# A change to a kernel

A Trainium2 kernel in raw Bass. Each change is traced through the code before it is run; then its result is given, and at the end why.

## The inputs

From the reference program:

~~~python
kernel_name = 'mk_seq_postln_d1_jaxref_r8_26aad3'
_drawn_inputs = setup_inputs
def setup_inputs(seed: int=0):
    np.random.seed(seed)
    _w = jnp.asarray
    def _L0_attn_setup():
        import jax, jax.numpy as jnp
        import numpy as np
        import math
        NUM_HEADS = 8
        D_HEAD = 128
        DEPTH = 1
        LAMBDA_INIT = 0.8 - 0.6 * math.exp(-0.3 * DEPTH)
        EPS = 1e-05
        key = jax.random.key(seed)
        ks = jax.random.split(key, 10)
        B, N, D = (2, 256, 128)
        s = 0.02
        return {'X': jax.random.normal(ks[0], (B, N, D), jnp.float32), 'Wq': jax.random.normal(ks[1], (2 * D_HEAD * NUM_HEADS, D), jnp.float32) * s, 'Wk': jax.random.normal(ks[2], (2 * D_HEAD * NUM_HEADS, D), jnp.float32) * s, 'Wv': jax.random.normal(ks[3], (2 * D_HEAD * NUM_HEADS, D), jnp.float32) * s, 'Wo': jax.random.normal(ks[4], (D, 2 * D_HEAD * NUM_HEADS), jnp.float32) * s, 'lambda_q1': jax.random.normal(ks[5], (NUM_HEADS, D_HEAD), jnp.float32) * 0.1, 'lambda_k1': jax.random.normal(ks[6], (NUM_HEADS, D_HEAD), jnp.float32) * 0.1, 'lambda_q2': jax.random.normal(ks[7], (NUM_HEADS, D_HEAD), jnp.float32) * 0.1, 'lambda_k2': jax.random.normal(ks[8], (NUM_HEADS, D_HEAD), jnp.float32) * 0.1, 'rms_scale': jnp.ones((2 * D_HEAD,), jnp.float32)}
    _L0_attn_in = _L0_attn_setup()
    def _L0_ffn_setup():
        import jax, jax.numpy as jnp
        import numpy as np
        NUM_EXPERTS = 8
        EXPERT_CAPACITY = 2.0
        key = jax.random.key(seed)
        k1, k2, k3, k4 = jax.random.split(key, 4)
        B, T, C, H, E = (4, 512, 128, 512, NUM_EXPERTS)
        x = jax.random.normal(k1, (B, T, C), jnp.float32)
        gate_w = jax.random.normal(k2, (C, E), jnp.float32) * 0.02
        w1 = jax.random.normal(k3, (E, C, H), jnp.float32) * 0.02
        w2 = jax.random.normal(k4, (E, H, C), jnp.float32) * 0.02
        return {'x': x, 'gate_w': gate_w, 'w1': w1, 'w2': w2}
    _L0_ffn_in = _L0_ffn_setup()
    _d = {'L0_attn_X': _L0_attn_in['X'], 'L0_attn_Wq': _L0_attn_in['Wq'], 'L0_attn_Wk': _L0_attn_in['Wk'], 'L0_attn_Wv': _L0_attn_in['Wv'], 'L0_attn_Wo': _L0_attn_in['Wo'], 'L0_attn_lambda_q1': _L0_attn_in['lambda_q1'], 'L0_attn_lambda_k1': _L0_attn_in['lambda_k1'], 'L0_attn_lambda_q2': _L0_attn_in['lambda_q2'], 'L0_attn_lambda_k2': _L0_attn_in['lambda_k2'], 'L0_attn_rms_scale': _L0_attn_in['rms_scale'], 'L0_ffn_gate_w': _L0_ffn_in['gate_w'], 'L0_ffn_w1': _L0_ffn_in['w1'], 'L0_ffn_w2': _L0_ffn_in['w2']}
    _x0 = _d['L0_attn_X']
    _d['L0_attn_X'] = jax.random.normal(jax.random.fold_in(jax.random.key(seed), 1), (2, 1024, 128), dtype=_x0.dtype)
    del _x0
    return _d
def setup_inputs(seed=0):
    import zlib
    import numpy as np
    out = dict(_drawn_inputs(seed))
    spreads = {'L0_attn_rms_scale': (1.0, 0.2)}
    factors = {'L0_attn_lambda_k2': 3.025, 'L0_ffn_gate_w': 5.373, 'L0_ffn_w1': 4.805, 'L0_ffn_w2': 4.739}
    for name, (base, spread) in spreads.items():
        noise = np.random.default_rng([zlib.crc32(name.encode()), seed]).standard_normal(out[name].shape)
        drawn = base * np.exp(spread * noise) if base else spread * noise
        out[name] = jnp.asarray(drawn.astype(out[name].dtype))
    for name, factor in factors.items():
        out[name] = (out[name] * factor).astype(out[name].dtype)
    return out
~~~

## The kernel

This version passes the check below. Parts that the changes do not touch are left out, as marked.

~~~python
import concourse.bass as bass
from concourse import mybir
from contextlib import ExitStack
import math
F32 = mybir.dt.float32
F32R = mybir.dt.float32r
I32 = mybir.dt.int32
BF16 = mybir.dt.bfloat16
ALU = mybir.AluOpType
ACT = mybir.ActivationFunctionType
AX = mybir.AxisListType
def need(eng, sem, value):
    if value <= 0:
        return
    eng.wait_ge(sem, value)
def build(nc, X, XT, Wq, Wk, Wv, WvT, WoT, lq1, lk1, lq2, lk2, rms_scale, gate_w, w1, w2, out):
    B, N, D = X.shape
    H, DH = lq1.shape
    DV = 2 * DH
    E = gate_w.shape[1]
    F = w1.shape[2]
    P = 128
    QT = N // P
    KT = N // P
# ... lines 25 to 28 left out
    NC = 512
    NCH = N // NC
    PER = KT // GT
    RING = 16
    CAP = int(2.0 * N / E)
# ... lines 34 to 36 left out
    WWN = DV + D
    FT = F // P
    CT = CAP // P
    XW = D + E
    JOBS = B * E
    REP = P // E
# ... lines 43 to 49 stand in the diff
    LAG_T1 = 3
    LAG_T2 = 4
    LAG_U = 8
# ... lines 53 to 65 left out
    G_VOTES = [102 + 2 * lv for lv in range(LEVELS)]
# ... lines 67 to 75 left out
    with ctx:
        def sb(name, shape, dt=F32):
            return ctx.enter_context(nc.sbuf_tensor(name, shape, dt))
# ... lines 79 to 82 left out
        xres = sb("xres", [P, B * QT, D])
        xk_hi = sb("xk_hi", [P, B * KT, D], F32R)
        xk_lo = sb("xk_lo", [P, B * KT, D], F32R)
        xt_hi = sb("xt_hi", [P, B * N], F32R)
# ... lines 87 to 91 left out
        at_hi = sb("at_hi", [P, 2, KT, NC], F32R)
        at_lo = sb("at_lo", [P, 2, KT, NC], F32R)
# ... lines 94 to 113 left out
        raw_a = sb("raw_a", [P, 2 * F])
# ... lines 115 to 133 left out
        flat = prob[:, :, :, :].rearrange("p a m n -> p (a m n)")
# ... lines 135 to 137 left out
        xg0 = sb("xg0", [P, E * CT * XW])
        sq = [xg0[:, 0:N], flat[:, N:2 * N], xk_part(xk_hi, 1), xk_part(xk_lo, 1)]
        x1t = [xg0[:, 0:N], flat[:, 0:N]]
        pr_rep = [xg0[:, N:2 * N], flat[:, 2 * N:3 * N]]
        rows = [xg0[:, 0:N], flat[:, 3 * N:4 * N]]
        tie = [xg0[:, N:2 * N], attn[:, 1, :]]
        misc = [xg0[:, N:2 * N], flat[:, N:2 * N]]
        gt, eq, ec, keep, sel, lc = ([misc[b][:, n * TB:(n + 1) * TB] for b in range(B)] for n in range(6))
        vals = [xg0[:, 2 * N:2 * N + TB], flat[:, N + 6 * TB:N + 7 * TB]]
        late = [xg0[:, 0:N], flat[:, 0:N]]
        bd = [late[b][:, 0:E * TB // 2].bitcast(BF16).rearrange("p (e t) -> p e t", t=TB) for b in range(B)]
        sgn = [[late[b][:, (h + 1) * E * TB // 2:(h + 2) * E * TB // 2].bitcast(BF16).rearrange("p (e t) -> p e t", t=TB)
                for h in range(CT)] for b in range(B)]
        acc_2 = [a.rearrange("p (t d) -> p t d", d=D) for a in (attn[:, 1, :], raw_a[:, :])]
# ... lines 152 to 156 left out
        w_hi = [w_part(q_hi, at_hi, e) for e in range(E)]
        w_lo = [w_part(q_lo, at_lo, e) for e in range(E)]
        raws = [a.rearrange("p (w f c) -> p w f c", w=2, f=FT) for a in (raw_a[:, :], attn[:, 0, :])]
        g_hi, g_lo = ([t[:, 1].rearrange("p k n -> p (k n)")[:, n * FT * CAP:(n + 1) * FT * CAP].rearrange(
            "p (f c) -> p f c", c=CAP) for n in range(2)] for t in (at_hi, at_lo))
        gelu = [attn[:, 2 + n, :].rearrange("p (f c) -> p f c", c=CAP) for n in range(2)]
# ... lines 163 to 175 stand in the diff
        slot_row = sb("slot_row", [P, CAP])
        slot_neg = sb("slot_neg", [P, CT])
        slot_row_i = sb("slot_row_i", [P, CAP], I32)
        slot_col_i = sb("slot_col_i", [P, CT], I32)
        tok_j = sb("tok_j", [P, 1], I32)
        tok_0 = sb("tok_0", [P, 1])
        tok_rows = sb("tok_rows", [P, E], BF16)
        tok_c = sb("tok_c", [P, CT * E])
        idx = sb("idx", [P, B, CT, E], I32)
        red = sb("red", [P, CT, E])
        tick = sb("tick", [P, 2])
        gate_s = sb("gate_s", [D, E])
        stat = sb("stat", [P, 4, B * QT])
        ln_eps = sb("ln_eps", [P, QT])
        pr = sb("pr", [P, B, QT, E])
        pst = sb("pst", [P, 3, QT])
        cumg = sb("cumg", [P, TB], BF16)
        begun = slot_row_i[:, :].bitcast(F32)
        grp = sb("grp", [P, P])
        tri = sb("tri", [P, P])
        part = sb("part", [P, 1], I32)
# ... lines 197 to 203 stand in the diff
        hit = sb("hit", [P, 1])
        n_gt = sb("n_gt", [P, 1])
        n_eq = sb("n_eq", [P, 1])
# ... lines 207 to 210 left out
        w_dram = nc.dram_tensor("w_dram", (B, E, N), F32).ap()
        xg_dram = [nc.dram_tensor(f"xg_dram{b}", (N, XW), F32).ap() for b in range(B)]
        acc_dram = [[nc.dram_tensor(f"acc_dram{b}{n}", (N, D), F32).ap() for n in range(2)] for b in range(B)]
        ring = [ps("ring_a", [P, N]), ps("ring_b", [P, N])]
        t_ps = ps("t_ps", [P, NC])
        x_ps = ps("x_ps", [P, NC])
        u_ps = ps("u_ps", [P, NC])
        o_ps = ps("o_ps", [P, NC])
        quarter = [ring[n // 2][:, (n % 2) * NC:(n % 2 + 1) * NC] for n in range(4)]
# ... lines 220 to 226 stand in the diff
        xt_in = [sem(f"xt_in{n}") for n in range(3)]
        x_in = [sem(f"x_in{b}") for b in range(B)]
        qk_in, vo_in, lam_in_s, rms_in = sem("qk_in"), sem("vo_in"), sem("lam_in_s"), sem("rms_in")
# ... lines 230 to 250 left out
        gate_in, x1t_ready, x1t_copied, gate_ready, gate_step, gate_exp = (
            sem("gate_in"), sem("x1t_ready"), sem("x1t_copied"), sem("gate_ready"), sem("gate_step"), sem("gate_exp"))
        rows_ready, rows_copied = sem("rows_ready"), sem("rows_copied")
        topk_const, const_step, base_zero = sem("topk_const"), sem("const_step"), sem("base_zero")
        cand_ready, cnt_ready, hit_ready, votes_ready, step_ready, next_ready = (
            sem("cand_ready"), sem("cnt_ready"), sem("hit_ready"), sem("votes_ready"), sem("step_ready"),
            sem("next_ready"))
        tie_step, w_stored, vals_in = sem("tie_step"), sem("w_stored"), sem("vals_in")
        lim_ready, off_ready, pick_ready, bd_ready, tok_ready, tok_copied = (
            sem("lim_ready"), sem("off_ready"), sem("pick_ready"), sem("bd_ready"), sem("tok_ready"), sem("tok_copied"))
        cum_ready, sgn_ready, red_ready, idx_ready = (
            sem("cum_ready"), sem("sgn_ready"), sem("red_ready"), sem("idx_ready"))
# ... lines 263 to 265 left out
        scattered = [sem(f"scattered{n}") for n in range(2)]
        w_in = [sem(f"w_in{n}") for n in range(2)]
        xg_in = [sem(f"xg_in{q}") for q in range(JOBS)]
        x2_in = [[sem(f"x2_in{b}{h}") for h in range(2)] for b in range(B)]
        w_hi_done, w_split = sem("w_hi_done"), sem("w_split")
        xs_ready, xs_hi_done, xs_split, up_ready, gelu_ready = (
            sem("xs_ready"), sem("xs_hi_done"), sem("xs_split"), sem("up_ready"), sem("gelu_ready"))
        g_hi_done, g_split, down_ready, yt_copied, y_ready, y_scaled = (
            sem("g_hi_done"), sem("g_split"), sem("down_ready"), sem("yt_copied"), sem("y_ready"), sem("y_scaled"))
# ... lines 275 to 277 left out
        O_HOME = {116: quarter[0], 117: quarter[1], 118: quarter[2], 119: quarter[3],
                  120: quarter[0], 121: quarter[1], 122: quarter[2], 123: quarter[3],
                  124: u_ps, 125: t_ps, 126: x_ps, 127: o_ps}
# ... lines 281 to 283 left out
            return (u_hi2, u_lo2) if g == 30 else (u_hi[:, :], u_lo[:, :])
        def t_bank(t, half):
            return x_ps if half == 0 and t > 124 else t_ps
# ... lines 287 to 292 stand in the diff
            return (t_ps, x_ps, u_ps, o_ps)[j // 2][:, (j % 2) * D:(j % 2 + 1) * D]
        def exists(t):
            return 0 <= t < TILES
        @block.sync
        def _(sp):
# ... lines 298 to 302 left out
            def load_qk(k):
                need(sp, m_ready, k)
                sp.dma_start(wq_s[:, :, :], wq_v[k % H]).then_inc(qk_in, 16)
                sp.dma_start(wk_s[:, :, :], wk_v[k % H]).then_inc(qk_in, 16)
            def load_vo(k):
                need(sp, wp_ready, k)
                need(sp, wl_split, k)
# ... lines 310 to 312 left out
            def store_x1(b):
                sp.wait_ge(ln_done, 2 * (b + 1))
                s = slice(b * QT, (b + 1) * QT)
                sp.dma_start(xg_dram[b][:, 0:D].rearrange("(t p) d -> p t d", p=P),
                             x1[:, s, :]).then_inc(xg_stored[b], 16)
                sp.dma_start(acc_dram[b][0].rearrange("(t p) d -> p t d", p=P),
                             x1[:, s, :]).then_inc(acc_stored[b], 16)
            def store_pn(b):
                sp.wait_ge(gate_step, 6 * b + 5)
                with nc.allow_non_contiguous_dma(reason="8 numbers a token, once"):
                    sp.dma_start(xg_dram[b][:, D:XW].rearrange("(t p) e -> p t e", p=P),
                                 pr[:, b]).then_inc(pn_stored[b], 16)
            def store_rows(b):
                sp.wait_ge(rows_copied, 2 * (b + 1))
                sp.dma_start(w_dram[b], rows[b][0:P:REP, :]).then_inc(w_stored, 16)
            def load_vals(b):
                sp.wait_ge(w_stored, 16 * (b + 1))
                sp.dma_start(vals[b], w_dram[b].rearrange("r (j t) -> (r j) t", t=TB)).then_inc(vals_in, 16)
# ... lines 331 to 345 left out
            for b in range(B):
                sp.dma_start(acc_dram[b][1].rearrange("(t p) d -> p t d", p=P),
                             zero[:, :].unsqueeze(1).broadcast_to([P, QT, D])).then_inc(acc_zero, 16)
# ... lines 349 to 362 left out
            for e in range(E):
                if e == 1:
                    sp.wait_ge(t_ready, 250)
                if e > 1:
                    sp.wait_ge(w_split, 2 * (e - 1))
# ... lines 368 to 373 left out
            for b in range(B):
                for n in range(2):
                    sp.wait_ge(scattered[n], 16 * CT * len([q for q in range(E * (b + 1)) if q % 2 == n and not mixes(q)]))
                for h in range(2):
                    s = slice(h * GT, (h + 1) * GT)
                    for n in range(2):
                        dst = x1[:, b * QT:(b + 1) * QT, :] if n == 0 else acc_2[b]
                        sp.dma_start(dst[:, s, :], acc_dram[b][n].rearrange("(t p) d -> p t d", p=P)[:, s, :]).then_inc(
# ... lines 382 to 390 left out
        def _(pool):
# ... lines 392 to 399 left out
            pool.memset(ln_eps[:, :], EPS * D).then_inc(eps_ready, 1)
            pool.memset(root_d[:, :], math.sqrt(D)).then_inc(eps_ready, 1)
            pool.memset(zero[:, :], 0.0).then_inc(zero_ready, 1)
            pool.memset(base[:, :], 0).then_inc(base_zero, 1)
            pool.wait_ge(eps_ready, 3)
            pool.iota(part[:, :], pattern=[[0, 1]], base=0, channel_multiplier=1).then_inc(topk_const, 1)
            pool.iota(slot_row_i[:, :], pattern=[[1, CAP]], base=0, channel_multiplier=0).then_inc(topk_const, 1)
            pool.iota(slot_col_i[:, :], pattern=[[P, CT]], base=0, channel_multiplier=1).then_inc(topk_const, 1)
# ... lines 408 to 410 left out
            pool.affine_select(out=by_group, in_=by_group, compare_op=ALU.is_ge, fill=0.0, base=0,
                               pattern=[[-REP, E], [0, REP]], channel_multiplier=1).then_inc(topk_const, 1)
            pool.wait_ge(topk_const, 5)
            pool.affine_select(out=by_group, in_=by_group, compare_op=ALU.is_ge, fill=0.0, base=REP - 1,
                               pattern=[[REP, E], [0, REP]], channel_multiplier=-1).then_inc(topk_const, 1)
# ... lines 416 to 450 left out
            def factor(t):
# ... lines 452 to 466 left out
                if t % GT == GT - 1:
                    g4 = slice(col - GT + 1, col + 1)
                    pool.wait_ge(s1sq_ready, t + 1)
                    need(pool, var_ready, t + 1 - RING)
                    pool.tensor_tensor(es1[:, g4], s1sq[:, g4], eps_c[:, 0:1].broadcast_to([P, GT]),
                                       ALU.mult).then_inc(es1_ready, 1)
            def norm(t):
# ... lines 474 to 478 left out
                need(pool, y_added, t - 1)
# ... lines 480 to 482 left out
            def combine(t):
                need(pool, t_ready, 2 * (t - AB + 1))
# ... lines 485 to 487 left out
                pool.tensor_tensor(attn[:, t % AB, :], prob[:, t % 2, 1, :], prob[:, t % 2, 0, :],
                                   ALU.add).then_inc(attn_ready, 1)
            def where(q, k):
# ... lines 491 to 510 stand in the diff
                pool.wait_ge(w_split, 2 * e)
                for w in range(2):
                    pool.wait_ge(w_hi_done, 2 * e + w + 1)
                    pool.tensor_tensor(w_lo[e][:, w], raws[e % 2][:, w], w_hi[e][:, w].bitcast(F32),
                                       ALU.subtract).then_inc(w_split, 1)
            for G in range(TILES):
# ... lines 517 to 530 left out
                if G >= G_GATHER:
# ... lines 532 to 534 left out
                    gather_rows(n // CT, n % CT)
# ... lines 536 to 541 left out
            for n in range(2, 6):
                gather_rows(n // CT, n % CT)
# ... lines 544 to 547 left out
            for n in range(6, 8):
                gather_rows(n // CT, n % CT)
            for e in range(E // 2, E):
                w_lower(e)
                for k in range(CT):
                    gather_rows(e, k)
            pool.wait_ge(w_split, 2 * E)
            pool.iota(tok_row, pattern=[[1, N]], base=0, channel_multiplier=0).then_inc(row_ready, 1)
# ... lines 556 to 570 stand in the diff
                    ln_pows(n, h)
        @block.scalar
        def _(act):
            act.wait_ge(lam_sum, 2)
            act.activation(lam_s[:, 2:4], lam_s[:, 0:2], ACT.Exp).then_inc(lam_exp, 1)
            for c in range(NCH):
                act.wait_ge(xt_in[c], 16)
                act.activation(xt_hi[:, c * NC:(c + 1) * NC], xt_raw[0][:, c * NC:(c + 1) * NC],
                               ACT.Copy).then_inc(xt_hi_done, 1)
            def q_round(k, m, c, src):
                act.wait_ge(q_ready, q_count(k, m, c))
                act.activation(q_hi[:, k % 2, m, c * NC:(c + 1) * NC], src, ACT.Copy).then_inc(q_hi_done, 1)
            def ln_squares(n, c):
                j = (n % B) * QT + c
                act.wait_ge(ln_mean, means(n, c))
                act.activation(sq[n][:, c * D:(c + 1) * D], x1[:, j, :], ACT.Square, bias=nmean[:, j:j + 1],
                               accum_out=stat[:, 0, j:j + 1]).then_inc(ln_sq, 1)
            def wh_part(k):
                act.wait_ge(vo_in, 48 * (k + 1))
                need(act, o_ready, QT * (k - 1))
                act.activation(ww_hi[:, k % 2, 0:DV], wvt_s[:, :], ACT.Copy).then_inc(wt_hi_done, 1)
            def at_high(t, half):
                g, c = t // GT, slice((t % GT) * P, (t % GT + 1) * P)
                act.wait_ge(t_ready, 2 * t + half + 1)
                if half == 0 and t % GT == 0:
                    need(act, u_ready, g - 1)
                act.activation(at_hi[:, g % 2, half * GT:(half + 1) * GT, c],
                               t_bank(t, half)[:, :].rearrange("p (k q) -> p k q", q=P),
                               ACT.Copy).then_inc(at_hi_done, 1)
            def exponential(t, m):
                par, col = t % 2, t % RING
                act.wait_ge(negmax_ready, 2 * t + m + 1)
                need(act, attn_ready, t - 1)
                if m == 0:
                    need(act, s1sq_ready, t - RING + 1)
# ... lines 606 to 608 left out
            def scale(t):
                par = t % 2
                act.wait_ge(coef_ready, t + 1)
                act.activation(prob[:, par, 1, :], prob[:, par, 1, :], ACT.Copy,
                               scale=coef[:, par:par + 1]).then_inc(scaled_ready, 1)
            def u_high(g):
                act.wait_ge(u_ready, g + 1)
                need(act, o_ready, GT * (g if g < 30 else g - 1))
                act.activation(u_parts(g)[0], (u_ps if g < 31 else o_ps)[:, :], ACT.Copy).then_inc(u_hi_done, 1)
            def out_square(t):
                par = t % 2
                act.wait_ge(o_ready, t + 1)
                need(act, var_ready, t - 1)
                need(act, ssq_ready, t - 1)
                act.activation(osq[:, par, :], o_bank(t)[:, 0:DV], ACT.Square,
                               accum_out=ssq[:, par:par + 1]).then_inc(ssq_ready, 1)
            def x1t_copy(b, h):
                act.wait_ge(x1t_ready, 2 * b + h + 1)
                act.activation(x1t[b][:, h * NC:(h + 1) * NC], half_ps[b][h][:, :], ACT.Copy).then_inc(x1t_copied, 1)
# ... lines 628 to 639 stand in the diff
                    if w == 0:
                        act.wait_ge(w_in[e % 2], 32 * (e // 2 + 1))
                        if e == E // 2:
                            act.wait_ge(u_ready, 31)
                    act.activation(w_hi[e][:, w], raws[e % 2][:, w], ACT.Copy).then_inc(w_hi_done, 1)
            def xs_round(q):
# ... lines 646 to 657 stand in the diff
                    xs_round(q + 1)
                if q < JOBS:
                    f = slice(2 * half, 2 * half + 2)
                    src = up_ps[half].rearrange("p (f c) -> p f c", c=CAP)
                    act.wait_ge(up_ready, n + 1)
                    need(act, g_split, n - 3)
                    act.activation(gelu[q % 2][:, f, :], src, ACT.Gelu).then_inc(gelu_ready, 1)
                    need(act, down_ready, q - 1)
                    act.activation(g_hi[q % 2][:, f, :], src, ACT.Gelu).then_inc(g_hi_done, 1)
            for c in range(NCH):
                for m in range(2):
                    q_round(0, m, c, (x_ps, t_ps, u_ps, o_ps)[2 * c + m][:, :])
            for G in range(TILES):
                k, s = (G - 1) // QT, (G - 1) % QT
                if G == 1:
                    for c in range(NCH):
                        act.wait_ge(xt_in[2], 16)
                        act.activation(xt_hi[:, N + c * NC:N + (c + 1) * NC], xt_raw[1][:, c * NC:(c + 1) * NC],
                                       ACT.Copy).then_inc(xt_hi_done, 1)
# ... lines 677 to 680 left out
                if s in X_Q and k + 1 < STEPS and G > 0:
                    q_round(k + 1, *X_Q[s], x_ps[:, :])
# ... lines 683 to 712 left out
            scale(127)
# ... lines 714 to 737 left out
            ffn(0)
            x1t_copy(1, 0)
            x1t_copy(1, 1)
            w_round(4)
            ffn(1)
# ... lines 743 to 759 stand in the diff
            for c in range(QT):
                ln_squares(3, c)
        @block.vector
        def _(dve):
            own = grp[:, :].rearrange("p (e j) -> p e j", j=REP)[:, :, 0]
# ... lines 765 to 774 left out
            dve.tensor_scalar(tok_j[:, :], part[:, :], REP - 1, TB.bit_length() - 1, ALU.bitwise_and,
                              ALU.logical_shift_left).then_inc(const_step, 1)
            dve.tensor_scalar(jtab[:, 0:1], part[:, :], 3, LB * (LEVELS - 1), ALU.bitwise_and,
                              ALU.logical_shift_left).then_inc(const_step, 1)
            for lv in range(1, LEVELS):
                dve.tensor_scalar(jtab[:, lv:lv + 1], part[:, :], REP - 1, LB * (LEVELS - 1 - lv), ALU.bitwise_and,
                                  ALU.logical_shift_left).then_inc(const_step, 1)
            dve.wait_ge(const_step, 3)
            dve.tensor_scalar(tok_0[:, :], tok_j[:, :], 1.0, TB / 2.0, ALU.mult, ALU.add).then_inc(const_step, 1)
# ... lines 784 to 816 left out
            def at_low(t, half):
                g = t // GT
                c, k = slice((t % GT) * P, (t % GT + 1) * P), slice(half * GT, (half + 1) * GT)
                dve.wait_ge(at_hi_done, 2 * t + half + 1)
                dve.tensor_tensor(at_lo[:, g % 2, k, c], t_bank(t, half)[:, :].rearrange("p (k q) -> p k q", q=P),
                                  at_hi[:, g % 2, k, c].bitcast(F32), ALU.subtract).then_inc(at_split, 1)
# ... lines 823 to 827 left out
            def add_out(t):
                j = t // BT * QT + t % QT
                dve.wait_ge(fac_ready, t + 1)
                dst = xres[:, j, :]
                sums = rsum[:, j:j + 1] if t % BT >= BT - QT else None
                dve.scalar_tensor_tensor(out=dst, in0=o_bank(t)[:, DV:WWN], scalar=fac[:, t % 2:t % 2 + 1],
                                         in1=dst, op0=ALU.mult, op1=ALU.add, accum_out=sums).then_inc(y_added, 1)
# ... lines 835 to 839 left out
            def wp_parts(k):
                par = k % 2
                dve.wait_ge(wp_ready, k + 1)
                dve.tensor_copy(ww_hi[:, par, DV:WWN], x_ps[:, 0:D]).then_inc(wp_hi_done, 1)
# ... lines 844 to 846 left out
            def ln_means(n, m):
# ... lines 848 to 853 left out
                dve.tensor_scalar(nmean[:, c], rsum[:, c], -1.0 / D, None, ALU.mult).then_inc(ln_mean, 1)
            def ln_sums():
                dve.wait_ge(ln_sq0, 1)
                dve.reduce_sum(stat[:, 0, 0:QT], sq[0].rearrange("p (t d) -> p t d", d=D), AX.X).then_inc(ln_ssq0, 1)
            def ln_vars(n, h):
                c = slice((n % B) * QT + h * GT, (n % B) * QT + (h + 1) * GT)
                dve.wait_ge(ln_sq, QT * (n - 1) + (h + 1) * GT)
                dve.tensor_scalar(stat[:, 1, c], stat[:, 0, c], 1.0 / D, EPS, ALU.mult, ALU.add).then_inc(ln_var, 1)
# ... lines 862 to 887 left out
            def mix_tokens():
                dve.wait_ge(idx_ready, CT * B)
                dve.tensor_copy(tok_f[:, :, :], idx[:, 1, :, E - MIX:E]).then_inc(tok_f_ready, 1)
# ... lines 891 to 896 left out
            def w_lower(e):
                for w in range(2):
                    dve.wait_ge(w_hi_done, 2 * e + w + 1)
                    dve.tensor_tensor(w_lo[e][:, w], raws[e % 2][:, w], w_hi[e][:, w].bitcast(F32),
                                      ALU.subtract).then_inc(w_split, 1)
            def over_e(a):
                return a.unsqueeze(2).broadcast_to([P, QT, E])
            def gate_max(b):
                lg = gate_ps[b].rearrange("p (t e) -> p t e", e=E)
                dve.wait_ge(gate_ready, b + 1)
                dve.tensor_reduce(pst[:, 0, :], lg, axis=AX.X, op=ALU.max).then_inc(gate_step, 1)
                dve.wait_ge(gate_step, 6 * b + 1)
                dve.tensor_tensor(pr[:, b], lg, over_e(pst[:, 0, :]), ALU.subtract).then_inc(gate_step, 1)
            def gate_norm(b):
                dve.wait_ge(gate_exp, b + 1)
                dve.reduce_sum(pst[:, 1, :], pr[:, b], AX.X).then_inc(gate_step, 1)
                dve.wait_ge(gate_step, 6 * b + 3)
                dve.reciprocal(pst[:, 2, :], pst[:, 1, :]).then_inc(gate_step, 1)
                dve.wait_ge(gate_step, 6 * b + 4)
                dve.tensor_tensor(pr[:, b], pr[:, b], over_e(pst[:, 2, :]), ALU.mult).then_inc(gate_step, 1)
            def gate_rep(b):
                dve.wait_ge(gate_step, 6 * b + 5)
                dve.tensor_copy(pr_rep[b].rearrange("p (t e j) -> p t e j", e=E, j=REP),
                                pr[:, b].unsqueeze(3).broadcast_to([P, QT, E, REP])).then_inc(gate_step, 1)
            def level_probe(b, lv):
                if lv == 0:
# ... lines 923 to 925 left out
                    return jtab[:, 0:1].bitcast(F32)
                dve.wait_ge(cand_ready, (LEVELS - 1) * b + lv)
                return cand[:, :].bitcast(F32)
            def level_half(lv, h):
                c = slice(h * NC, (h + 1) * NC)
                dve.tensor_scalar(tie[0][:, c], rows[0][:, c], level_probe(0, lv), None, ALU.is_ge, ALU.add,
                                  accum_out=cnt[:, h:h + 1]).then_inc(cnt_ready, 1)
                if h == 1:
                    dve.wait_ge(cnt_ready, 2 * (lv + 1))
                    dve.tensor_scalar(hit[:, :], cnt[:, 0:1], cnt[:, 1:2], CAP - 0.5, ALU.add,
                                      ALU.is_ge).then_inc(hit_ready, 1)
            def level_count(b, lv):
                dve.tensor_scalar(tie[b], rows[b], level_probe(b, lv), None, ALU.is_ge, ALU.add,
                                  accum_out=cnt[:, 0:1]).then_inc(cnt_ready, 1)
# ... lines 940 to 970 stand in the diff
                dve.tensor_scalar(eq[b], vals[b], thr, None, ALU.is_equal, ALU.add,
                                  accum_out=n_eq[:, :]).then_inc(tie_step, 1)
                dve.wait_ge(tie_step, 11 * b + 2)
                dve.tensor_tensor_scan(ec[b], eq[b], eq[b], 0.0, ALU.add, ALU.max).then_inc(tie_step, 1)
            def ties_limit(b):
                dve.wait_ge(lim_ready, b + 1)
                dve.tensor_scalar(lim[:, :], spare[b][:, 0:1], -1.0, float(CAP), ALU.mult,
# ... lines 978 to 990 left out
            def ties_pick(b):
# ... lines 992 to 996 left out
                dve.scalar_tensor_tensor(out=pick[:, :], in0=slot_row[:, :], scalar=end[:, :], in1=begun,
                                         op0=ALU.is_lt, op1=ALU.mult).then_inc(pick_ready, 1)
            def ties_spread(b):
                dve.tensor_tensor(bd[b], cumg[:, :].unsqueeze(1).broadcast_to([P, E, TB]),
                                  own.unsqueeze(2).broadcast_to([P, E, TB]), ALU.mult).then_inc(bd_ready, 1)
            def token_copy(b):
                dve.wait_ge(tok_ready, b + 1)
                dve.tensor_copy(tok_c[:, :], spare[b][:, 2:2 + CT * E]).then_inc(tok_copied, 1)
            def indices(b, h):
                dve.wait_ge(sgn_ready, CT * b + h + 1)
                dve.reduce_sum(red[:, h, :], sgn[b][h], AX.X).then_inc(red_ready, 1)
                dve.wait_ge(tok_copied, b + 1)
                dve.wait_ge(red_ready, CT * b + h + 1)
                dve.scalar_tensor_tensor(out=idx[:, b, h, :], in0=red[:, h, :], scalar=-0.5,
                                         in1=tok_c[:, h * E:(h + 1) * E], op0=ALU.mult,
                                         op1=ALU.add).then_inc(idx_ready, 1)
# ... lines 1013 to 1016 left out
            def ffn(n):
                q, half = n // 2, n % 2
                if n == 2 * E:
                    xs_lower(E)
# ... lines 1021 to 1033 stand in the diff
                    dve.wait_ge(gelu_ready, n + 1)
                    dve.wait_ge(g_hi_done, n + 1)
                    dve.tensor_tensor(g_lo[q % 2][:, f, :], gelu[q % 2][:, f, :], g_hi[q % 2][:, f, :].bitcast(F32),
                                      ALU.subtract).then_inc(g_split, 1)
            m_parts(0, ring[1][:, 0:2 * D])
            for n in range(NCH):
                xt_lower(n)
            for c in range(NCH):
                for m in range(2):
                    q_part(0, m, c, (x_ps, t_ps, u_ps, o_ps)[2 * c + m][:, :])
# ... lines 1044 to 1052 left out
            for G in range(TILES):
# ... lines 1054 to 1057 left out
                if s in X_Q and k + 1 < STEPS and G > 0:
                    q_part(k + 1, *X_Q[s], x_ps[:, :])
                if s == X_M and k + 1 < STEPS:
                    m_parts(k + 1, x_ps[:, 0:2 * D])
# ... lines 1062 to 1140 left out
            ln_end(1, 1)
            w_lower(3)
            ffn(0)
# ... lines 1144 to 1174 stand in the diff
            ffn(2 * JOBS + 1)
            add_parts(1)
            ln_means(2, 1)
            ffn(2 * JOBS + 3)
# ... lines 1179 to 1192 left out
        def _(pe):
            def three(dst, a_hi, a_lo, b_hi, b_lo, start=True, stop=True):
                pe.matmul(dst, a_hi, b_hi, start=start, stop=False)
                pe.matmul(dst, a_hi, b_lo, start=False, stop=False)
                return pe.matmul(dst, a_lo, b_hi, start=False, stop=stop)
            def m_product(k, dst):
                pe.wait_ge(qk_in, 32 * (k + 1))
                for m in range(2):
                    last_m = pe.matmul(dst[:, m * D:(m + 1) * D], wq_s[:, m, :], wk_s[:, m, :],
                                       start=True, stop=True)
                last_m.then_inc(m_ready, 1)
            def q_product(k, m, c, dst):
                cols = slice(k // H * N + c * NC, k // H * N + (c + 1) * NC)
                three(dst, m_hi[:, m, :], m_lo[:, m, :], xt_hi[:, cols], xt_lo[:, cols]).then_inc(q_ready, 1)
            def scores(t, m, c):
                k, qt = t // QT, t % QT
                b, q = k // H, slice(qt * P, (qt + 1) * P)
                if c == 0:
                    need(pe, prob_ready, 2 * (t - 1) + m + 1)
# ... lines 1212 to 1226 left out
            def context_part(g, j):
                b = g // (BT // GT)
                dst = u_ps if g < 31 else o_ps
# ... lines 1230 to 1260 left out
            def row_transposes(b, h):
                if h == 0:
                    pe.wait_ge(gate_step, 6 * (b + 1))
                for j in range(GT):
                    last_r = pe.transpose(half_ps[b][h][:, j * P:(j + 1) * P],
                                          pr_rep[b][:, (h * GT + j) * P:(h * GT + j + 1) * P], ident[:, :])
                last_r.then_inc(rows_ready, 1)
            def votes(b, lv):
                pe.wait_ge(topk_const, 7)
                pe.wait_ge(hit_ready, LEVELS * b + lv + 1)
# ... lines 1271 to 1278 left out
            def tokens(b):
                pe.wait_ge(pick_ready, b + 1)
                pe.wait_ge(const_step, 13)
                for h in range(CT):
                    last_k = pe.matmul(spare[b][:, 2 + h * E:2 + (h + 1) * E], pick[:, h * P:(h + 1) * P],
                                       tok_rows[:, :], start=True, stop=True)
# ... lines 1285 to 1291 stand in the diff
            for c in range(NCH):
                pe.wait_ge(xt_split, c + 1)
                for m in range(2):
                    q_product(0, m, c, (x_ps, t_ps, u_ps, o_ps)[2 * c + m][:, :])
            pe.wait_ge(lam_diag, 1)
            pe.matmul(ring[1][:, NC:NC + H], ones[0:H, :], lam_d[:, :], start=True, stop=True).then_inc(lam_ps, 1)
            for G in range(TILES):
# ... lines 1299 to 1314 left out
                if exists(t):
                    need(pe, y_added, t)
                    output(t)
                if exists(G - LAG_T2):
                    need(pe, at_split, 2 * (G - LAG_T2) + 1)
# ... lines 1320 to 1353 left out
                if s == X_WP:
# ... lines 1355 to 1358 left out
                    else:
                        pe.wait_ge(wp_split, k)
                        pe.wait_ge(sgn_ready, CT)
# ... lines 1362 to 1417 left out
            def rows_in(q):
                pe.wait_ge(xg_in[q], 16 * CT)
                if q < 2:
                    pe.wait_ge(y_added, TILES)
                need(pe, xs_split, q - 1)
                for k in range(CT):
                    last_x = pe.transpose(xs_ps[q % 2][:, k * P:(k + 1) * P], xg[q // E][:, q % E, k, 0:D], ident[:, :])
                last_x.then_inc(xs_ready, 1)
            def up(n):
                q, half = n // 2, n % 2
                if half == 0:
                    pe.wait_ge(xs_split, q + 1)
                    pe.wait_ge(w_split, 2 * min(q + 1, E))
                need(pe, gelu_ready, n - 1)
                need(pe, g_hi_done, n - 1)
                for f in range(2 * half, 2 * half + 2):
                    last_u = three(up_ps[half][:, (f % 2) * CAP:(f % 2 + 1) * CAP], w_hi[q % E][:, 0, f, :],
                                   w_lo[q % E][:, 0, f, :], xs_hi[q % 2], xs_lo[q % 2])
                last_u.then_inc(up_ready, 1)
            def down(n):
                q, half = n // 2, n % 2
                if half == 0:
                    need(pe, yt_copied, q)
                pe.wait_ge(g_split, n + 1)
                pe.wait_ge(g_hi_done, n + 1)
                for f in range(2 * half, 2 * half + 2):
                    last_d = three(dn_ps, w_hi[q % E][:, 1, f, :], w_lo[q % E][:, 1, f, :],
                                   g_hi[q % 2][:, f, :], g_lo[q % 2][:, f, :], start=(f == 0), stop=(f == FT - 1))
                if half == 1:
# ... lines 1447 to 1459 stand in the diff
                        last_m = pe.matmul(mix_home(j), one_hot[m][k][:, j * P:(j + 1) * P].bitcast(F32),
                                           y_mix[m][:, k, :], start=(m == 0 and k == 0 and j % 2 == 0),
                                           stop=(m == MIX - 1 and k == CT - 1 and j % 2 == 1))
                    if m == MIX - 1 and j % 2 == 1:
                        last_m.then_inc(mixed, 1)
            def ffn(n):
                q, half = n // 2, n % 2
                if half == 1 and 0 <= q - 2 < JOBS:
                    rows_out(q - 2)
                if 0 <= n - 3 < 2 * JOBS:
                    down(n - 3)
                if n == 2 * E:
                    rows_in(E)
                if half == 0 and q + 1 < JOBS and q + 1 != E:
                    rows_in(q + 1)
                if q < JOBS:
                    up(n)
            rows_in(0)
            ffn(0)
            ffn(1)
            x1_transposes(1, 0)
            x1_transposes(1, 1)
            ffn(2)
            gate(1)
            ffn(3)
            row_transposes(1, 0)
            row_transposes(1, 1)
            for lv in range(LEVELS):
# ... lines 1488 to 1509 stand in the diff
        "L0_ffn_gate_w", "L0_ffn_w1", "L0_ffn_w2"]
_TURNED = {"L0_attn_X": "L0_attn_X_T", "L0_attn_Wv": "L0_attn_Wv_T", "L0_attn_Wo": "L0_attn_Wo_T"}
def kernel(**inputs):
# ... lines 1513 to 1531 left out
~~~

## The check

Each version is built for the chip and then run in the instruction-level simulator with its race detector on. The run must end, and the outputs must be finite and agree with the reference within bounds. A version can fail by a data race, a semaphore race, a deadlock, NaN or inf, wrong values, a read of memory that it has not written, or a refusal by the build. The simulator fills memory that was never written with NaN and refuses most reads of bytes that still belong to an earlier tile.

## Change 1, to the kernel above

~~~diff
--- before.py
+++ after.py
@@ -43,7 +43,8 @@
     LB = REP.bit_length() - 1
     TB = N // REP
     LEVELS = 8
-    MIX = 3
+    MIX = 4
+    YB = 6
     assert LEVELS * LB == 32 and REP == 16 and E * TB == NC and CT == 2 and FT == 4 and NCH == 2
     LAG_E = 1
     LAG_C = 1
@@ -163,13 +164,16 @@
         xs_hi, xs_lo = ([xk_part(t, 0)[:, n * CAP:(n + 1) * CAP] for n in range(2)] for t in (xk_hi, xk_lo))
         u_hi2, u_lo2 = (xk_part(t, 0)[:, 2 * CAP:2 * CAP + NC] for t in (xk_hi, xk_lo))
         yt = [osq[:, n, :] for n in range(2)]
-        yr = [flat[:, c:c + CAP].rearrange("p (k d) -> p k d", d=D) for c in (N - CAP, N + 7 * TB)]
+        yr = [a.rearrange("p (k d) -> p k d", d=D)
+              for a in (flat[:, N - CAP:N], flat[:, N + 7 * TB:N + 7 * TB + CAP],
+                        *(raw_a[:, n * CAP:(n + 1) * CAP] for n in range(4)))]
         xg = [a.rearrange("p (e k c) -> p e k c", k=CT, c=XW)
               for a in (xg0[:, :], flat[:, 4 * N - E * CT * XW:4 * N])]
-        y_mix = [flat[:, n * CAP:(n + 1) * CAP].rearrange("p (k d) -> p k d", d=D) for n in range(MIX)]
+        y_mix = [flat[:, c:c + CAP].rearrange("p (k d) -> p k d", d=D) for c in (0, CAP, 2 * CAP, N)]
         tok_row = attn[:, 0, :].bitcast(I32)
         one_hot = [[xt_hi[:, 0:N], xt_hi[:, N:2 * N]], [xt_lo[:, 0:N], xt_lo[:, N:2 * N]],
-                   [t[:, 1].rearrange("p k n -> p (k n)")[:, 2 * N:3 * N] for t in (at_hi, at_lo)]]
+                   *([t[:, 1].rearrange("p k n -> p (k n)")[:, c * N:(c + 1) * N] for c in (2, 3)]
+                     for t in (at_hi, at_lo))]
         tok_f = sb("tok_f", [P, CT, MIX])
         pick = sb("pick", [P, CAP], BF16)
         zero = sb("zero", [P, D])
@@ -197,7 +201,6 @@
         rep_j = sb("rep_j", [P, 2], I32)
         jtab = sb("jtab", [P, LEVELS], I32)
         base = sb("base", [P, B], I32)
-        base_j = sb("base_j", [P, 1], I32)
         cand = sb("cand", [P, 1], I32)
         step = sb("step", [P, 1], I32)
         cnt = sb("cnt", [P, 2])
@@ -220,7 +223,7 @@
         spare = [o_ps[:, WWN:NC], x_ps[:, 0:NC - WWN]]
         half_ps = [[x_ps, x_ps], [t_ps, x_ps]]
         gate_ps = [o_ps[:, WWN:WWN + QT * E], t_ps[:, 0:QT * E]]
-        cum_ps = [x_ps, t_ps]
+        cum_ps = [[x_ps, x_ps], [t_ps, x_ps]]
         xs_ps = [u_ps[:, 0:CAP], o_ps[:, 0:CAP]]
         up_ps = [quarter[0], quarter[1]]
         dn_ps, yo_ps = quarter[2][:, 0:CAP], quarter[3][:, 0:CAP]
@@ -287,6 +290,8 @@
         block = ctx.enter_context(nc.Block())
         def means(n, c=QT - 1):
             return sum(len(m) for m in MEANS[:n]) + [hi > c for _, hi in MEANS[n]].index(True) + 1
+        def y_count(q):
+            return q + 1 + min(q + 1, E)
         def mixes(q):
             return q >= JOBS - MIX
         def mix_home(j):
@@ -491,20 +496,22 @@
                 return bass.IndirectOffsetOnAxis(ap=idx[:, q // E, k, q % E:q % E + 1], axis=0)
             def gather_rows(q, k):
                 b = q // E
+                if q % E == 0:
+                    pool.wait_ge(idx_ready, CT * b + k + 1)
                 pool.indirect_dma_start(out=xg[b][:, q % E, k, :], out_offset=None, in_=xg_dram[b],
                                         in_offset=where(q, k), bounds_check=N - 1).then_inc(xg_in[q], 16)
             def gather_ready(b):
-                pool.wait_ge(idx_ready, CT * (b + 1))
+                pool.wait_ge(idx_ready, CT * b + 1)
                 pool.wait_ge(xg_stored[b], 16)
                 pool.wait_ge(pn_stored[b], 16)
             def scatter(q):
                 if q % E == 0:
                     pool.wait_ge(acc_zero, 16 * B)
                     pool.wait_ge(acc_stored[q // E], 16)
-                pool.wait_ge(y_scaled, q + 1)
+                pool.wait_ge(y_scaled, y_count(q))
                 need(pool, scattered[q % 2], 16 * CT * (q // 2))
                 for k in range(CT):
-                    pool.indirect_dma_start(out=acc_dram[q // E][q % 2], out_offset=where(q, k), in_=yr[q % 2][:, k, :],
+                    pool.indirect_dma_start(out=acc_dram[q // E][q % 2], out_offset=where(q, k), in_=yr[q % YB][:, k, :],
                                             in_offset=None, bounds_check=N - 1,
                                             compute_op=ALU.add).then_inc(scattered[q % 2], 16)
             def w_lower(e):
@@ -556,15 +563,10 @@
             for q in range(5):
                 scatter(q)
             gather_ready(1)
-            for q in range(E, E + 4):
+            for q in range(E, JOBS):
                 for k in range(CT):
                     gather_rows(q, k)
-            for q in range(E + 4, JOBS):
-                if q - E + 1 < E:
-                    scatter(q - E + 1)
-                for k in range(CT):
-                    gather_rows(q, k)
-            for q in range(E, JOBS - MIX):
+            for q in range(5, JOBS - MIX):
                 scatter(q)
             for n in range(B, 2 * B):
                 for h in range(2):
@@ -628,12 +630,16 @@
             def gate_exps(b):
                 act.wait_ge(gate_step, 6 * b + 2)
                 act.activation(pr[:, b], pr[:, b], ACT.Exp).then_inc(gate_exp, 1)
+            def gate_rep(b):
+                act.wait_ge(gate_step, 6 * b + 5)
+                act.activation(pr_rep[b].rearrange("p (t e j) -> p t e j", e=E, j=REP),
+                               pr[:, b].unsqueeze(3).broadcast_to([P, QT, E, REP]), ACT.Copy).then_inc(gate_step, 1)
             def rows_copy(b, h):
                 act.wait_ge(rows_ready, 2 * b + h + 1)
                 act.activation(rows[b][:, h * NC:(h + 1) * NC], half_ps[b][h][:, :], ACT.Copy).then_inc(rows_copied, 1)
             def signs(b, h):
                 act.wait_ge(cum_ready, CT * b + h + 1)
-                act.activation(sgn[b][h], cum_ps[b][:, :].rearrange("p (e t) -> p e t", t=TB), ACT.Sign,
+                act.activation(sgn[b][h], cum_ps[b][h][:, :].rearrange("p (e t) -> p e t", t=TB), ACT.Sign,
                                bias=slot_neg[:, h:h + 1]).then_inc(sgn_ready, 1)
             def w_round(e):
                 for w in range(2):
@@ -646,12 +652,23 @@
                 act.wait_ge(xs_ready, q + 1)
                 need(act, up_ready, 2 * (q - 1))
                 act.activation(xs_hi[q % 2], xs_ps[q % 2], ACT.Copy).then_inc(xs_hi_done, 1)
+            def y_scale(y):
+                act.wait_ge(y_ready, y + 1)
+                if y == 2:
+                    act.wait_ge(w_split, 2 * (E - 1))
+                if y >= YB:
+                    act.wait_ge(scattered[y % 2], 16 * CT * ((y - YB) // 2 + 1))
+                for k in range(CT):
+                    act.activation(yr[y % YB][:, k, :], yo_ps[:, k * D:(k + 1) * D], ACT.Copy,
+                                   scale=xg[0][:, y, k, D + y:D + y + 1]).then_inc(y_scaled, 1)
             def ffn(n):
                 q, half = n // 2, n % 2
                 if half == 0 and 0 <= q - 2 < JOBS:
                     act.wait_ge(down_ready, q - 1)
                     need(act, y_ready, q - 3)
                     act.activation(yt[q % 2], dn_ps, ACT.Copy).then_inc(yt_copied, 1)
+                if half == 1 and 0 <= q - 2 < E:
+                    y_scale(q - 2)
                 if n == 2 * E:
                     xs_round(E)
                 if half == 0 and q + 1 < JOBS and q + 1 != E:
@@ -743,17 +760,18 @@
             ffn(2)
             act.activation(tick[:, 1:2], eps_c[:, :], ACT.Exp).then_inc(ticked, 1)
             gate_exps(1)
+            gate_rep(1)
             w_round(5)
             ffn(3)
             rows_copy(1, 1)
             w_round(6)
             ffn(4)
             w_round(7)
-            for n in range(5, 14):
+            for n in range(5, 11):
                 ffn(n)
             signs(1, 0)
             signs(1, 1)
-            for n in range(14, 2 * JOBS + 3):
+            for n in range(11, 2 * JOBS + 3):
                 ffn(n)
             for c in range(QT):
                 ln_squares(2, c)
@@ -940,31 +958,25 @@
                 dve.wait_ge(cnt_ready, 2 * LEVELS + lv + 1)
                 dve.tensor_scalar(hit[:, :], cnt[:, 0:1], CAP - 0.5, None, ALU.is_ge).then_inc(hit_ready, 1)
             def level_base(b, lv):
-                n = (2 * LEVELS - 1) * b
                 if lv > 0:
                     dve.tensor_scalar(base[:, b:b + 1], base[:, b:b + 1], step[:, :], None,
                                       ALU.bitwise_or).then_inc(next_ready, 1)
-                    dve.wait_ge(next_ready, n + 2 * lv)
-                if lv < LEVELS - 1:
-                    dve.tensor_scalar(base_j[:, :], base[:, b:b + 1], jtab[:, lv + 1:lv + 2], None,
-                                      ALU.bitwise_or).then_inc(next_ready, 1)
             def level_step(b, lv):
-                n = (2 * LEVELS - 1) * b
+                need(dve, next_ready, LEVELS * b + lv)
                 dve.wait_ge(votes_ready, LEVELS * b + lv + 1)
                 less, unit = (-4.0, 2 ** (LB * (LEVELS - 1) - 2)) if lv == 0 else (-1.0, 2 ** (LB * (LEVELS - 1 - lv)))
                 dve.tensor_scalar(step[:, :], spare[b][:, 0:1], less, float(unit), ALU.add,
                                   ALU.mult).then_inc(step_ready, 1)
                 dve.wait_ge(step_ready, LEVELS * b + lv + 1)
                 if lv < LEVELS - 1:
-                    dve.wait_ge(next_ready, n + 2 * lv + 1)
-                    dve.tensor_scalar(cand[:, :], base_j[:, :], step[:, :], None, ALU.bitwise_or).then_inc(cand_ready, 1)
+                    dve.tensor_scalar(cand[:, :], base[:, b:b + 1], step[:, :], jtab[:, lv + 1:lv + 2], ALU.bitwise_or,
+                                      ALU.bitwise_or).then_inc(cand_ready, 1)
                 else:
-                    dve.wait_ge(next_ready, n + 2 * lv)
                     dve.tensor_scalar(base[:, b:b + 1], base[:, b:b + 1], step[:, :], None,
                                       ALU.bitwise_or).then_inc(next_ready, 1)
             def ties_count(b):
                 thr = base[:, b:b + 1].bitcast(F32)
-                dve.wait_ge(next_ready, (2 * LEVELS - 1) * (b + 1))
+                dve.wait_ge(next_ready, LEVELS * (b + 1))
                 dve.wait_ge(vals_in, 16 * (b + 1))
                 dve.tensor_scalar(gt[b], vals[b], thr, None, ALU.is_gt, ALU.add,
                                   accum_out=n_gt[:, :]).then_inc(tie_step, 1)
@@ -1021,13 +1033,13 @@
                 if half == 0 and q + 1 < JOBS and q + 1 != E:
                     xs_lower(q + 1)
                 y = q - 2
-                if half == 1 and 0 <= y < JOBS:
+                if half == 1 and E <= y < JOBS:
                     dve.wait_ge(y_ready, y + 1)
                     if not mixes(y):
-                        need(dve, scattered[y % 2], 16 * CT * (y // 2))
-                    dst = y_mix[y - (JOBS - MIX)] if mixes(y) else yr[y % 2]
+                        dve.wait_ge(scattered[y % 2], 16 * CT * ((y - YB) // 2 + 1))
+                    dst = y_mix[y - (JOBS - MIX)] if mixes(y) else yr[y % YB]
                     dve.tensor_tensor(dst, yo_ps.rearrange("p (k d) -> p k d", d=D),
-                                      xg[y // E][:, y % E, :, D + y % E:D + y % E + 1].broadcast_to([P, CT, D]),
+                                      xg[1][:, y % E, :, D + y % E:D + y % E + 1].broadcast_to([P, CT, D]),
                                       ALU.mult).then_inc(y_scaled, 1)
                 if q < JOBS:
                     f = slice(2 * half, 2 * half + 2)
@@ -1144,31 +1156,27 @@
             gate_max(1)
             ffn(1)
             gate_norm(1)
-            gate_rep(1)
-            ffn(2)
             dve.wait_ge(rows_ready, 3)
             dve.tensor_copy(rows[1][:, 0:NC], t_ps[:, :]).then_inc(rows_copied, 1)
             for lv in range(LEVELS):
                 level_count(1, lv)
                 level_base(1, lv)
-                ffn(3 + lv)
+                ffn(2 + lv)
                 level_step(1, lv)
             ties_count(1)
-            ffn(11)
+            ffn(10)
             ties_limit(1)
             ties_choose(1)
             ties_offset(1)
             ties_pick(1)
             ties_spread(1)
-            ffn(12)
             token_copy(1)
             indices(1, 0)
-            ffn(13)
             indices(1, 1)
             mix_tokens()
-            for n in range(14, 2 * JOBS):
+            for n in range(11, 2 * JOBS):
                 ffn(n)
-                if n in (14, 16, 18):
+                if n in (14, 16, 18, 20):
                     one_hots((n - 14) // 2)
             add_parts(0)
             ln_means(2, 0)
@@ -1285,7 +1293,9 @@
                 last_k.then_inc(tok_ready, 1)
             def counts(b, h):
                 pe.wait_ge(bd_ready, b + 1)
-                pe.matmul(cum_ps[b][:, :], pick[:, h * P:(h + 1) * P], bd[b].rearrange("p e t -> p (e t)"),
+                if b == 1 and h == 1:
+                    pe.wait_ge(tok_copied, 2)
+                pe.matmul(cum_ps[b][h][:, :], pick[:, h * P:(h + 1) * P], bd[b].rearrange("p e t -> p (e t)"),
                           start=True, stop=True).then_inc(cum_ready, 1)
             m_product(0, ring[1])
             pe.wait_ge(m_split, 1)
@@ -1447,13 +1457,13 @@
                     last_d.then_inc(down_ready, 1)
             def rows_out(q):
                 pe.wait_ge(yt_copied, q + 1)
-                need(pe, y_scaled, q)
+                need(pe, y_scaled, y_count(q - 1))
                 for k in range(CT):
                     last_t = pe.transpose(yo_ps[:, k * P:(k + 1) * P], yt[q % 2][:, k * P:(k + 1) * P], ident[:, :])
                 last_t.then_inc(y_ready, 1)
             def mix(q):
                 m = q - (JOBS - MIX)
-                pe.wait_ge(y_scaled, q + 1)
+                pe.wait_ge(y_scaled, y_count(q))
                 pe.wait_ge(hot_ready, CT * (m + 1))
                 for j in range(QT):
                     for k in range(CT):
@@ -1488,22 +1498,15 @@
                 if lv > 0:
                     ffn(4 + lv - 1)
                 votes(1, lv)
-            ffn(11)
             limit(1)
-            ffn(12)
             offset(1)
             tokens(1)
-            ffn(13)
             counts(1, 0)
-            ffn(14)
-            pe.wait_ge(sgn_ready, CT + 1)
             counts(1, 1)
-            for n in range(15, 2 * JOBS + 4):
+            for n in range(11, 2 * JOBS + 4):
                 ffn(n)
-                if n == 2 * JOBS:
-                    mix(JOBS - 3)
-                if n == 2 * JOBS + 2:
-                    mix(JOBS - 2)
+                if n in (2 * JOBS - 2, 2 * JOBS, 2 * JOBS + 2):
+                    mix(JOBS - MIX + (n - 2 * JOBS + 2) // 2)
             mix(JOBS - 1)
 _INS = ["L0_attn_X", "L0_attn_Wq", "L0_attn_Wk", "L0_attn_Wv", "L0_attn_lambda_q1",
         "L0_attn_lambda_k1", "L0_attn_lambda_q2", "L0_attn_lambda_k2", "L0_attn_rms_scale",
~~~

### Trace

1. Diff inventory, in order.
 - `MIX` 3→4, `YB = 6`.
 - `yr` gets six slots: flat 768:1024, flat 1472:1728, and four quarters of `raw_a`.
 - `y_mix` gets a fourth slot, flat 1024:1280. `one_hot` becomes four pairs, and the last two are the 2N:4N parts of `at_hi[:,1]` and `at_lo[:,1]`.
 - `base_j` goes. `cum_ps` becomes per half: b=1 uses `t_ps`, then `x_ps`.
 - `y_count` is added. In Pool, `gather_ready` now waits for one `idx_ready` instead of two, `gather_rows` waits per k at q%E==0, and the scatters are reordered.
 - ACT gains `gate_rep` and `y_scale` (y<8), and runs `signs(1,·)` after ffn(10).
 - In DVE, `level_base`/`level_step` are simplified, y is scaled only for y≥8, and the ffn calls are shifted.
 - In PE, `counts` waits `tok_copied`, the `sgn_ready` wait goes, and mixes run at n=30, 32, 34 and the end.

2. Sizes: N=1024, E=8, CAP=256, CT=2, TB=64, XW=136, JOBS=16. `flat` holds 4096 words. `xg[1]` is flat 1920:4096. misc[1] is 1024:1408, vals[1] is 1408:1472, late[1] is 0:768 in use, pr_rep[1] is 2048:3072 and rows[1] is 3072:4096. The two flat slots of `yr` touch none of the live ones. y_mix[3] overlaps gt/eq/ec/keep of batch 1, but DVE writes it at ffn(35), long after its own ties code and the chain through PE.

3. Are the new one-hot bytes free? `at_hi[:,1]` is 8*512=4096 words. `g_hi` takes n*1024 for n<2, so 0:2048. The one-hots take 2048:4096. `w_part` is left out; eight experts of 1024 words fill `q_hi` (4096) and half 0 of `at_hi`, which fits `if e == E // 2: act.wait_ge(u_ready, 31)`. `tok_f` is sized by MIX and `idx[:, 1, :, E - MIX:E]` gives experts 4..7, that is jobs 12..15. Calls at n=14,16,18,20 give m=0..3. Consistent.

4. `raw_a` as yr[2..5]: who still reads it? raws[0] serves even experts, the last being 6. `if y == 2: act.wait_ge(w_split, 2 * (E - 1))` waits 14. Pool's `w_lower(7)` first waits 14 itself, so 14 cannot include expert 7 and does include expert 6. Each lower part follows `w_hi_done`. At the end SP loads acc_2[1] over `raw_a`; for b=1 it waits 16*2*6=192 on each `scattered`, so all twelve scatters have read their rows. Closed.

5. Slot reuse. y=6: `(6-6)//2+1`=1, scattered[0]≥32, scatter 0 done, slot 0. y=7: scattered[1]≥32, slot 1. y=8 on DVE: 64, scatters 0 and 2, slot 2. y=11: scattered[1]≥96, scatter 5, slot 5. `need(pool, scattered[q % 2], 16 * CT * (q // 2))` keeps only one job's two DMAs outstanding per semaphore, so the Trainium skill's DMA warning about two DMAs in flight filling one another's count is met by waiting for the pair's full 32.

6. `y_scaled` now has two writers. ACT adds two per y<8, DVE one per y≥8. `y_count(0)`=2, `y_count(7)`=16, `y_count(8)`=17, `y_count(12)`=21. DVE's first increment needs `y_ready` 9, which PE issues only after `need(pe, y_scaled, y_count(q - 1))`=16. `rows_out(0)` gets y_count(-1)=0, which is skipped. No mixed count is possible.

7. New ACT operands. `y_scale` reads PSUM `yo_ps`, a [P,1] fp32 scale from `xg[0]`, and writes SBUF: legal. The column is D+y, the same as D+y%E. `gate_rep(1)` waits gate_step 11, makes 12, and PE waits 12. Its input `pr` was completed by DVE's fifth step, so the data is there.

8. Top-k. cand was (base|jtab)|step and is now base|step|jtab, with both pointer scalars int32, so one dtype as the Trainium skill's Vector page requires. `next_ready`: seven from `level_base` lv=1..7 plus one at lv=7, total 8 per batch. `need(dve, next_ready, LEVELS * b + lv)` is 0 at (0,0), 7 at (0,7), 8 at (1,0), 15 at (1,7). `ties_count` waits 8(b+1). The old step is consumed before step is rewritten. Closed.

9. Does the shifted order deadlock? PE runs ffn(3) before `row_transposes(1,0)`. That needs down(0): g_split 1, from DVE ffn(0), and up(3): gelu_ready 2, from ACT ffn(1). ACT reaches `gate_rep(1)` after ffn(2), which needs up_ready 3 and xs_ready 3 from PE ffn(2), where up(2) needs xs_split 2, given by DVE ffn(0). DVE then waits rows_ready 3 with ffn(2) still undone, and PE needs nothing of it yet.
 At middle level lv=4 PE has done ffn(7): down(4) needs g_split 5, and DVE has passed ffn(5). PE ffn(8) then needs xs_split 5, given by xs_lower(4) in DVE ffn(6), at level 4 before its step.
 Last: PE ffn(10) needs g_split 8 and xs_split 6, and DVE has passed ffn(8) by then. DVE ffn(10) needs ACT ffn(10), whose down_ready 4 is in PE ffn(10). ACT then waits for cum_ready, which DVE's ties code and PE's counts give without ACT ffn(11). No cycle.

10. Pool: scatters 0..4 need ACT y_scale up to 4, at ACT ffn(13), after signs. Then the batch 1 gathers need idx, present by then. PE rows_in(8) comes at n=16. Scatter 5 is behind those gathers, and DVE's first need of it is y=11. y_scale(2) needs w_split 14, where ACT has already done w_round(6) and w_round(7). No cycle.

11. PSUM. `counts(1,0)` writes `t_ps`, whose last readers, gate_max and the rows copy, are before bd_ready 2 on DVE. `counts(1,1)` writes `x_ps` over spare[1]; the new `pe.wait_ge(tok_copied, 2)` covers the last reader. Mix at n=30 writes u_ps and o_ps, where xs_ps lives: up(30) waited xs_split 16, so job 15's reads of o_ps are finished. x_ps and t_ps were read by `signs`; y_scaled 21 comes from DVE after `indices` waited sgn_ready. Nothing else starts in those four banks during the mixes, so accumulation holds.

12. The weaker gather wait. For b=1, xg[1] avoids late[1], and k=1 waits idx_ready 4. For b=0, xg[0][:,0,0] is xg0 0:136, and bd[0] is xg0 0:256, read by PE `counts(0,1)`. Could gather(0,0), with only idx_ready 1, overwrite bd[0] under that matmul? idx_ready 1 implies sgn_ready 1, not cum_ready 2, so the printed idx wait alone does not order them.

13. Following step 12: the later gathers n=2.. come after the G loop, so the loop issues n=0 and 1, suggesting `G_GATHER` 126. By then Pool has passed `combine(124)`, whose `need(pool..., t_ready, 2 * (t - AB + 1))`, with AB apparently 4, covers tile 120, transposed in PE at about G=124. PE's `pe.wait_ge(sgn_ready, CT)` at X_WP places both counts before the last wp product. If counts(0,1) is issued in PE before those transposes, `t_ready` orders it, since matmuls complete in program order. The lines that place counts(0,1) and the first gather are left out, so this stays open but leans closed.

14. Weighing: counts, slots, banks and the deadlock walk close. The riskiest new access is gather(0,0) over bd[0], for which Pool's `t_ready` wait in `combine` is the likely closing line. If it fails, it is a data race. The forecast is a pass.

Verdict before the run: it passes the check (chance of passing: 73 in 100).

### Result

The version passed the check.

## Why change 1 passed

A near version failed with a data race:

~~~text
RaceCondition: Single-core race (core 0)
WRITE(step) without proper synchronization with prior op READ(step) which is DVE instruction #975, but this WRITE is only synchronized with DVE instructions through #974.
Prior Instruction I-7861 : DVE TensorScalarPtr out=[dt.int32@base_set+1:[[2, 128], [1, 1]]] in=[dt.int32@base_set+1:[[2, 128], [1, 1]], dt.int32@step_set:[[1, 128], [1, 1]]] op0=AluOpType.bitwise_or reverse0=False op1=AluOpType.bypass reverse1=False apply_transpose=False is_tensor_scalar_addr=False is_scalar_tensor_tensor=False is_tensor_tensor_scan=False negate_second_output=False  update:S[next_ready]++1
[cut]
~~~

From that version to this one:

~~~diff
--- before.py
+++ after.py
@@ -963,4 +963,5 @@
                                       ALU.bitwise_or).then_inc(next_ready, 1)
             def level_step(b, lv):
+                need(dve, next_ready, LEVELS * b + lv)
                 dve.wait_ge(votes_ready, LEVELS * b + lv + 1)
                 less, unit = (-4.0, 2 ** (LB * (LEVELS - 1) - 2)) if lv == 0 else (-1.0, 2 ** (LB * (LEVELS - 1 - lv)))
@@ -968,5 +969,4 @@
                                   ALU.mult).then_inc(step_ready, 1)
                 dve.wait_ge(step_ready, LEVELS * b + lv + 1)
-                need(dve, next_ready, LEVELS * b + lv)
                 if lv < LEVELS - 1:
                     dve.tensor_scalar(cand[:, :], base[:, b:b + 1], step[:, :], jtab[:, lv + 1:lv + 2], ALU.bitwise_or,
~~~

The most fragile place is `step`. `level_base` reads it in the OR into `base`, then `level_step` overwrites it, both on DVE. In the kernel before the change, `dve.wait_ge(next_ready, n + 2 * lv)` inside `level_base` ordered that read for `lv` > 0. The change removes this wait along with `base_j`.

The replacement is `need(dve, next_ready, LEVELS * b + lv)`, which stands before the write. Batch b contributes `lv` increments by that point and each earlier batch 8, so the waits are exact: 7 at (0,7), 8 at (1,0), 15 at (1,7).

The near version has the same wait after the write of `step`. It protects the later read of `base`, but comes too late for the overwrite. The message names I-7861, which reads `step_set` into `base_set+1` (batch 1) and increments `next_ready`. The unsynchronized write is likely `level_step` of the same level, which the message does not name.

The rule comes from the message: the detector wants a DVE overwrite ordered after an earlier DVE read. The Trainium skill's VectorE page shows stale same-engine read-after-write, and also says the next op starts once the pipe empties, except that one that is not held starts earlier. It does not settle this write-after-read on a chip (not run).

The trace in hindsight. The forecast was right. Step 8 decided it: it quotes the wait, recounts 8 increments a batch and says "The old step is consumed before step is rewritten", though it does not name the removed wait that did this before. Step 12 reads printed lines and leaves a question open; step 13 answers it from left-out lines: `G_GATHER` 126, AB 4 and the place of the batch 0 counts are guesses. The pass settles in the simulator that `bd[0]` is ordered against the first gather, but not that `t_ready` is what orders it. It also bears out the deadlock walk of steps 9 and 10 and the slot reuse of step 5.

To carry over. When a temporary and its intermediate wait are removed from a same-engine loop, check that some wait still orders the last read of each reused scalar before its overwrite, and that it stands before the writing instruction rather than after it.
